# Start-up staging of the eight small embedding tables and the first-layer weights: new staging places, with the zero fill, loads and hi/lo splits reordered around them

A Trainium2 kernel in raw Bass, reviewed for correctness before it was run.

## The reference

~~~python
import numpy as np
import jax
import jax.numpy as jnp
def _softmax(x, axis=-1):
    return jax.nn.softmax(x, axis=axis)
def _gelu(x):
    return jax.nn.gelu(x, approximate=True)
def _silu(x):
    return jax.nn.silu(x)
def _sigmoid(x):
    return jax.nn.sigmoid(x)
def _layernorm(x, axis=-1, eps=1e-05):
    m = jnp.mean(x, axis=axis, keepdims=True)
    v = jnp.var(x, axis=axis, keepdims=True)
    return (x - m) / jnp.sqrt(v + eps)
def _scatter_add(tgt, idx, src, axis=0):
    return tgt.at[idx].add(src)
def _segment_sum(src, seg, n):
    return jax.ops.segment_sum(src, seg, n)
kernel_name = 'mk_dlrm_tower_d1_rec_r8_925222'
def setup_inputs(seed: int=0):
    np.random.seed(seed)
    _w = jnp.asarray
    def _rec_inputs():
        import jax
        import jax.numpy as jnp
        _tk = jax.random.key(seed)
        ids = jnp.stack([jax.random.randint(jax.random.fold_in(_tk, 200 + f), (2048,), 0, v, jnp.int32) for f, v in enumerate([1250, 1250, 125000, 12500, 12500, 12500, 1000, 12500, 1250, 12500, 1000, 12500, 1000, 12500, 1000, 1250, 1000, 1000, 1000, 1000, 1250, 1250, 1000, 12500, 1250, 1250])], axis=1)
        tbl_0 = 0.05 * jax.random.normal(jax.random.fold_in(_tk, 500 + 0), (1250, 128), jnp.float32)
        tbl_1 = 0.05 * jax.random.normal(jax.random.fold_in(_tk, 500 + 1), (1250, 128), jnp.float32)
        tbl_2 = 0.05 * jax.random.normal(jax.random.fold_in(_tk, 500 + 2), (125000, 128), jnp.float32)
        tbl_3 = 0.05 * jax.random.normal(jax.random.fold_in(_tk, 500 + 3), (12500, 128), jnp.float32)
        tbl_4 = 0.05 * jax.random.normal(jax.random.fold_in(_tk, 500 + 4), (12500, 128), jnp.float32)
        tbl_5 = 0.05 * jax.random.normal(jax.random.fold_in(_tk, 500 + 5), (12500, 128), jnp.float32)
        tbl_6 = 0.05 * jax.random.normal(jax.random.fold_in(_tk, 500 + 6), (1000, 128), jnp.float32)
        tbl_7 = 0.05 * jax.random.normal(jax.random.fold_in(_tk, 500 + 7), (12500, 128), jnp.float32)
        tbl_8 = 0.05 * jax.random.normal(jax.random.fold_in(_tk, 500 + 8), (1250, 128), jnp.float32)
        tbl_9 = 0.05 * jax.random.normal(jax.random.fold_in(_tk, 500 + 9), (12500, 128), jnp.float32)
        tbl_10 = 0.05 * jax.random.normal(jax.random.fold_in(_tk, 500 + 10), (1000, 128), jnp.float32)
        tbl_11 = 0.05 * jax.random.normal(jax.random.fold_in(_tk, 500 + 11), (12500, 128), jnp.float32)
        tbl_12 = 0.05 * jax.random.normal(jax.random.fold_in(_tk, 500 + 12), (1000, 128), jnp.float32)
        tbl_13 = 0.05 * jax.random.normal(jax.random.fold_in(_tk, 500 + 13), (12500, 128), jnp.float32)
        tbl_14 = 0.05 * jax.random.normal(jax.random.fold_in(_tk, 500 + 14), (1000, 128), jnp.float32)
        tbl_15 = 0.05 * jax.random.normal(jax.random.fold_in(_tk, 500 + 15), (1250, 128), jnp.float32)
        tbl_16 = 0.05 * jax.random.normal(jax.random.fold_in(_tk, 500 + 16), (1000, 128), jnp.float32)
        tbl_17 = 0.05 * jax.random.normal(jax.random.fold_in(_tk, 500 + 17), (1000, 128), jnp.float32)
        tbl_18 = 0.05 * jax.random.normal(jax.random.fold_in(_tk, 500 + 18), (1000, 128), jnp.float32)
        tbl_19 = 0.05 * jax.random.normal(jax.random.fold_in(_tk, 500 + 19), (1000, 128), jnp.float32)
        tbl_20 = 0.05 * jax.random.normal(jax.random.fold_in(_tk, 500 + 20), (1250, 128), jnp.float32)
        tbl_21 = 0.05 * jax.random.normal(jax.random.fold_in(_tk, 500 + 21), (1250, 128), jnp.float32)
        tbl_22 = 0.05 * jax.random.normal(jax.random.fold_in(_tk, 500 + 22), (1000, 128), jnp.float32)
        tbl_23 = 0.05 * jax.random.normal(jax.random.fold_in(_tk, 500 + 23), (12500, 128), jnp.float32)
        tbl_24 = 0.05 * jax.random.normal(jax.random.fold_in(_tk, 500 + 24), (1250, 128), jnp.float32)
        tbl_25 = 0.05 * jax.random.normal(jax.random.fold_in(_tk, 500 + 25), (1250, 128), jnp.float32)
        _rk = jax.random.fold_in(_tk, 7)
        r_bottom_output = -0.000520686 + 1.00062 * jax.random.normal(jax.random.fold_in(_rk, 101), (2048, 128), jnp.float32)
        W_top1 = 0.0456912 * jax.random.normal(jax.random.fold_in(_tk, 801), (479, 512), jnp.float32)
        W_top2 = 0.0441942 * jax.random.normal(jax.random.fold_in(_tk, 802), (512, 256), jnp.float32)
        W_top3 = 0.0625 * jax.random.normal(jax.random.fold_in(_tk, 803), (256, 1), jnp.float32)
        b_top1 = jnp.zeros((512,), jnp.float32)
        b_top2 = jnp.zeros((256,), jnp.float32)
        return (r_bottom_output, ids, tbl_0, tbl_1, tbl_2, tbl_3, tbl_4, tbl_5, tbl_6, tbl_7, tbl_8, tbl_9, tbl_10, tbl_11, tbl_12, tbl_13, tbl_14, tbl_15, tbl_16, tbl_17, tbl_18, tbl_19, tbl_20, tbl_21, tbl_22, tbl_23, tbl_24, tbl_25, W_top1, b_top1, W_top2, b_top2, W_top3)
    r_bottom_output, ids, tbl_0, tbl_1, tbl_2, tbl_3, tbl_4, tbl_5, tbl_6, tbl_7, tbl_8, tbl_9, tbl_10, tbl_11, tbl_12, tbl_13, tbl_14, tbl_15, tbl_16, tbl_17, tbl_18, tbl_19, tbl_20, tbl_21, tbl_22, tbl_23, tbl_24, tbl_25, W_top1, b_top1, W_top2, b_top2, W_top3 = _rec_inputs()
    def _L0_rec_setup():
        import jax, jax.numpy as jnp
        import numpy as np
        NUM_FEATURES = 27
        _TRIU_I, _TRIU_J = np.triu_indices(NUM_FEATURES, k=1)
        key = jax.random.key(seed)
        k1, k2 = jax.random.split(key)
        bottom_output = jax.random.normal(k1, (2048, 128), dtype=jnp.float32)
        embeddings = jax.random.normal(k2, (2048, 26, 128), dtype=jnp.float32)
        return {'bottom_output': bottom_output, 'embeddings': embeddings}
    _L0_rec_all = _L0_rec_setup()
    _L0_rec_in = {k: v for k, v in _L0_rec_all.items() if k in ()}
    del _L0_rec_all
    return {'r_bottom_output': r_bottom_output, 'ids': ids, 'tbl_0': tbl_0, 'tbl_1': tbl_1, 'tbl_2': tbl_2, 'tbl_3': tbl_3, 'tbl_4': tbl_4, 'tbl_5': tbl_5, 'tbl_6': tbl_6, 'tbl_7': tbl_7, 'tbl_8': tbl_8, 'tbl_9': tbl_9, 'tbl_10': tbl_10, 'tbl_11': tbl_11, 'tbl_12': tbl_12, 'tbl_13': tbl_13, 'tbl_14': tbl_14, 'tbl_15': tbl_15, 'tbl_16': tbl_16, 'tbl_17': tbl_17, 'tbl_18': tbl_18, 'tbl_19': tbl_19, 'tbl_20': tbl_20, 'tbl_21': tbl_21, 'tbl_22': tbl_22, 'tbl_23': tbl_23, 'tbl_24': tbl_24, 'tbl_25': tbl_25, 'W_top1': W_top1, 'b_top1': b_top1, 'W_top2': W_top2, 'b_top2': b_top2, 'W_top3': W_top3}
def reference(r_bottom_output, ids, tbl_0, tbl_1, tbl_2, tbl_3, tbl_4, tbl_5, tbl_6, tbl_7, tbl_8, tbl_9, tbl_10, tbl_11, tbl_12, tbl_13, tbl_14, tbl_15, tbl_16, tbl_17, tbl_18, tbl_19, tbl_20, tbl_21, tbl_22, tbl_23, tbl_24, tbl_25, W_top1, b_top1, W_top2, b_top2, W_top3):
    import jax
    import jax.numpy as jnp
    def _L0_rec_ref(bottom_output, embeddings):
        import jax, jax.numpy as jnp
        import numpy as np
        NUM_FEATURES = 27
        _TRIU_I, _TRIU_J = np.triu_indices(NUM_FEATURES, k=1)
        all_emb = jnp.concatenate([bottom_output[:, None, :], embeddings], axis=1)
        gram = jnp.einsum('bfd,bgd->bfg', all_emb, all_emb)
        return gram[:, _TRIU_I, _TRIU_J]
    e = jnp.stack([tbl_0[ids[:, 0]], tbl_1[ids[:, 1]], tbl_2[ids[:, 2]], tbl_3[ids[:, 3]], tbl_4[ids[:, 4]], tbl_5[ids[:, 5]], tbl_6[ids[:, 6]], tbl_7[ids[:, 7]], tbl_8[ids[:, 8]], tbl_9[ids[:, 9]], tbl_10[ids[:, 10]], tbl_11[ids[:, 11]], tbl_12[ids[:, 12]], tbl_13[ids[:, 13]], tbl_14[ids[:, 14]], tbl_15[ids[:, 15]], tbl_16[ids[:, 16]], tbl_17[ids[:, 17]], tbl_18[ids[:, 18]], tbl_19[ids[:, 19]], tbl_20[ids[:, 20]], tbl_21[ids[:, 21]], tbl_22[ids[:, 22]], tbl_23[ids[:, 23]], tbl_24[ids[:, 24]], tbl_25[ids[:, 25]]], axis=1)
    z = _L0_rec_ref(r_bottom_output, e)
    z = z.reshape(z.shape[0], -1)
    h = jnp.concatenate([z, r_bottom_output], axis=1)
    h = jnp.maximum(h @ W_top1 + b_top1, 0.0)
    h = jnp.maximum(h @ W_top2 + b_top2, 0.0)
    y = h @ W_top3
    return y
_drawn_inputs = setup_inputs
def setup_inputs(seed=0):
    import zlib
    import numpy as np
    out = dict(_drawn_inputs(seed))
    spreads = {'b_top1': (0.0, 0.1), 'b_top2': (0.0, 0.1)}
    factors = {}
    for name, (base, spread) in spreads.items():
        noise = np.random.default_rng([zlib.crc32(name.encode()), seed]).standard_normal(out[name].shape)
        drawn = base * np.exp(spread * noise) if base else spread * noise
        out[name] = jnp.asarray(drawn.astype(out[name].dtype))
    for name, factor in factors.items():
        out[name] = (out[name] * factor).astype(out[name].dtype)
    return out
~~~

## The kernel before

This version passed the check below.

~~~python
from contextlib import ExitStack
import concourse.bass as bass
from concourse import mybir
LOOKED_UP = 8
def choose_tables(rows):
    small = sorted(sorted(range(len(rows)), key=lambda t: (rows[t], t))[:LOOKED_UP])
    return [t for t in range(len(rows)) if t not in small], small
def pack_groups(places):
    wanted = {7: 24, 5: 18}
    groups, start = [], 0
    for k in range(places // 3):
        height = min(wanted.get(k, 3 * k + 2), places - 1)
        groups.append((start, height, [j for j in range(3 * k, 3 * k + 3) if j > 0]))
        start += height
    return groups
def pair_order(places, features):
    def row(i, j):
        a, b = sorted((features[i], features[j]))
        return a * places - a * (a + 1) // 2 + b - a - 1
    order = []
    for _, _, cols in pack_groups(places):
        for i in range(cols[-1]):
            order += [row(i, j) for j in cols if j > i]
    return order
def dlrm_tower(nc, bottom, ids, id_rows, tables, small_tables, w1, w1_bottom, b1, w2, b2, w3, y_out):
    f32, f32r, i32 = mybir.dt.float32, mybir.dt.float32r, mybir.dt.int32
    ACT = mybir.ActivationFunctionType
    ALU = mybir.AluOpType
    BATCH, D = bottom.shape
    P = 128
    TILE = P
    HALVES = 2
    UNIT = TILE * HALVES
    UNITS = BATCH // UNIT
    SLOTS = 2 * HALVES
    H1, H2 = w1.shape[1], w2.shape[1]
    N1, N2 = H1 // P, H2 // P
    GATHERED, K = len(tables), len(small_tables)
    E = GATHERED + 1
    PLACES = E + K
    FB = 4
    TURNS = -(-E // FB)
    EVAC = HALVES * TURNS + K
    J = PLACES - 1
    ROWS = small_tables[0].shape[0]
    RCH = 8
    RP = ROWS // RCH
    assert RP * RCH == ROWS and RP <= P and all(t.shape[0] == ROWS for t in small_tables)
    HOT = 4
    PIECES = K * RCH // HOT
    RING = 4
    assert RCH == 2 * HOT and PIECES % RING == 0
    Q = 4
    QP = P // Q
    XB = 16
    BANKS = UNIT // Q // XB
    QX = UNIT // Q
    GROUPS = pack_groups(PLACES)
    PACK = 3
    CHUNKS = PACK + 1
    assert sum(h for _, h, _ in GROUPS) == P
    PACKS = Q * len(GROUPS)
    TURNED = 3
    assert EVAC % TURNED == 0
    ctx = ExitStack()
    with ctx:
        def sb(name, shape, dt):
            return ctx.enter_context(nc.sbuf_tensor(name, shape, dt))
        def pb(name, shape):
            return ctx.enter_context(nc.psum_tensor(name, shape, f32))
        def sem(name):
            return ctx.enter_context(nc.semaphore(name))
        emb = [sb(f"emb{s}", [P, E, D], f32) for s in range(SLOTS)]
        idx = [sb(f"idx{s}", [P, GATHERED], i32) for s in range(SLOTS)]
        xt = sb("xt", [P, UNIT, PLACES], f32)
        tab_hi = sb("tab_hi", [RP, K, RCH * D], f32r)
        tab_lo = sb("tab_lo", [RP, K, RCH * D], f32r)
        id_bc = sb("id_bc", [P, K, UNIT], i32)
        hot = sb("hot", [RP, RING, HOT, UNIT], f32r)
        row_i = sb("row_i", [P, RCH], i32)
        gram_sb = sb("gram_sb", [P, J, QX], f32)
        pairs = sb("pairs", [P, Q, PACK, QX], f32)
        pairs_hi = sb("pairs_hi", [P, PACK, UNIT], f32r)
        pairs_lo = sb("pairs_lo", [P, PACK, UNIT], f32r)
        bot_hi = sb("bot_hi", [P, UNIT], f32r)
        bot_lo = sb("bot_lo", [P, UNIT], f32r)
        w1_hi = sb("w1_hi", [P, CHUNKS, H1], f32r)
        w1_lo = sb("w1_lo", [P, CHUNKS, H1], f32r)
        w2_hi = sb("w2_hi", [P, N1, H2], f32r)
        w2_lo = sb("w2_lo", [P, N1, H2], f32r)
        w3_sb = sb("w3_sb", [P, N2], f32)
        b1_sb = sb("b1_sb", [P, N1], f32)
        b2_sb = sb("b2_sb", [P, N2], f32)
        h1_f = sb("h1_f", [P, 2, UNIT], f32)
        h1_hi = sb("h1_hi", [P, N1, UNIT], f32r)
        h1_lo = sb("h1_lo", [P, N1, UNIT], f32r)
        h2_sb = sb("h2_sb", [P, N2, UNIT], f32)
        y_sb = h2_sb[0:1, 0, :]
        ident = sb("ident", [P, P], f32)
        def stage(tensor, at, width):
            flat = tensor.rearrange("p a b -> p (a b)")
            return flat[:, at:at + width]
        w1_stage = stage(emb[3][:, :, :], 0, PACK * H1)
        bottom_stage = stage(emb[3][:, :, :], PACK * H1, H1)
        w2_stage = stage(emb[2][:, :, :], 0, N1 * H2)
        TAB = RCH * D
        IN_XT = 5
        spots = ([stage(xt[:, :, :], n * TAB, TAB) for n in range(IN_XT)]
                 + [stage(emb[1][:, :, :], 0, TAB), stage(gram_sb[:, :, :], 0, TAB),
                    stage(emb[2][:, :, :], N1 * H2, TAB)])
        assert K == len(spots) and N1 * H2 + TAB <= E * D
        tab_stage = [spot[0:RP, :] for spot in spots]
        turned = pb("turned", [P, TURNED, FB * P])
        grams = pb("grams", [P, 2, 512])
        layer = pb("layer", [P, 2, 512])
        row_of = pb("row_of", [P, 512])
        gathered = [[sem(f"gathered{s}_{g}") for g in range(TURNS)] for s in range(SLOTS)]
        idx_in = [sem(f"idx_in{s}") for s in range(SLOTS)]
        bottom_in = [sem(f"bottom_in{s}") for s in range(SLOTS)]
        stage_zero = sem("stage_zero")
        tab_in = [sem(f"tab_in{t}") for t in range(K)]
        w1_in = sem("w1_in")
        w2_in = sem("w2_in")
        small_in = sem("small_in")
        tab_hi_done = sem("tab_hi_done")
        tab_split = sem("tab_split")
        w_hi_done = sem("w_hi_done")
        w_split = sem("w_split")
        pad_zero = sem("pad_zero")
        ident_zero = sem("ident_zero")
        ident_ready = sem("ident_ready")
        rows_made = sem("rows_made")
        rows_ready = sem("rows_ready")
        tile_begun = sem("tile_begun")
        ids_in = sem("ids_in")
        hot_ready = sem("hot_ready")
        hot_first_used = sem("hot_first_used")
        turned_ready = sem("turned_ready")
        looked_up = sem("looked_up")
        xt_ready = sem("xt_ready")
        bot_hi_ready = sem("bot_hi_ready")
        bot_lo_ready = sem("bot_lo_ready")
        gram_ready = sem("gram_ready")
        gram_out = [sem("gram_out_by_scalar"), sem("gram_out_by_vector")]
        packed = sem("packed")
        packed_by_pool = sem("packed_by_pool")
        pairs_hi_ready = sem("pairs_hi_ready")
        pairs_lo_ready = sem("pairs_lo_ready")
        layer1_done = sem("layer1_done")
        h1_hi_ready = sem("h1_hi_ready")
        h1_f_ready = sem("h1_f_ready")
        h1_lo_ready = sem("h1_lo_ready")
        layer2_done = sem("layer2_done")
        h2_ready = sem("h2_ready")
        layer3_done = sem("layer3_done")
        y_ready = sem("y_ready")
        y_stored = sem("y_stored")
        y_free = sem("y_free")
        block = ctx.enter_context(nc.Block())
        def places_of(g):
            return range(g * FB, min((g + 1) * FB, E))
        def first(u):
            return isinstance(u, int) and u == 0
        def last_unit(u):
            return isinstance(u, int) and u == UNITS - 1
        LOOKS = [("look", None, t) for t in range(K)]
        TURN0, TURN1 = ([("turn", h, g) for g in range(TURNS)] for h in range(HALVES))
        ITEMS = []
        for n in range(K):
            ITEMS.append(LOOKS[n])
            if n < TURNS:
                ITEMS.append(TURN0[n])
            else:
                ITEMS += TURN1[2 * (n - TURNS):2 * (n - TURNS) + 2]
        AHEAD = 5
        EARLY = [item for item in ITEMS if item not in TURN1]
        def over_units(engine, step, apart=1):
            pairs_of_units = (UNITS - 1 - apart) // 2
            step(0, 0)
            with engine.Fori(0, pairs_of_units) as v:
                step(v * 2 + 1, 1)
                step(v * 2 + 2, 0)
            for u in range(1 + 2 * pairs_of_units, UNITS):
                step(u, u % 2)
        def fills_of(u):
            if not last_unit(u):
                return [(range(Q), n * XB) for n in range(BANKS)]
            return [(tiles, n * XB) for tiles in (range(0, Q // 2), range(Q // 2, Q)) for n in range(BANKS)]
        def copy_gram(engine, copy, u, n):
            tiles, at = fills_of(u)[n]
            rows = slice(tiles[0] * QP, (tiles[-1] + 1) * QP)
            engine.wait_ge(gram_ready, u * BANKS + n + 1)
            copy(gram_sb[rows, :, at:at + XB],
                 grams[rows, n % 2, 0:XB * J].rearrange("p (x j) -> p j x", j=J)).then_inc(gram_out[n % 2], 1)
        def send_packs(engine, numbers, done):
            for number in numbers:
                (start, height, cols), q = GROUPS[number // Q], number % Q
                engine.dma_start(
                    pairs[start:start + height, q, PACK - len(cols):PACK, :].rearrange("p c x -> p (c x)"),
                    gram_sb[q * QP:q * QP + height, cols[0] - 1:cols[-1], :].rearrange("p j x -> p (j x)"),
                ).then_inc(done, 16)
        def all_packed(engine, u):
            by_pool = len(POOL_PACKS) * 16 if last_unit(u) else 0
            engine.wait_ge(packed, (u + 1) * PACKS * 16 - by_pool)
            if by_pool:
                engine.wait_ge(packed_by_pool, by_pool)
        FIRST_PACKS, SECOND_PACKS = ([n for n in range(PACKS) if n % Q in tiles]
                                     for tiles in ((0, 1), (2, 3)))
        POOL_PACKS = SECOND_PACKS[1::5] + SECOND_PACKS[3::5]
        SP_PACKS = [n for n in SECOND_PACKS if n not in POOL_PACKS]
        @block.sync
        def _(sp):
            def load_tile(t, s):
                sp.dma_start(idx[s][:, :], ids[bass.ds(t * TILE, TILE), :]).then_inc(idx_in[s], 16)
                sp.dma_start(emb[s][:, 0, :], bottom[bass.ds(t * TILE, TILE), :]).then_inc(bottom_in[s], 16)
            sp.sem_inc(y_free, 1)
            load_tile(0, 0)
            sp.dma_start(id_bc[:, :, :], id_rows[:, 0:UNIT].partition_broadcast(P)).then_inc(ids_in, 16)
            for t in range(K):
                sp.dma_start(tab_stage[t], small_tables[t].rearrange("(p c) d -> p (c d)", c=RCH))\
                  .then_inc(tab_in[t], 16)
            sp.dma_start(w2_stage.rearrange("p (k n) -> p k n", k=N1),
                         w2.rearrange("(k p) n -> p k n", p=P)).then_inc(w2_in, 16)
            sp.dma_start(bottom_stage, w1_bottom).then_inc(w1_in, 16)
            sp.dma_start(b1_sb[:, :], b1).then_inc(small_in, 16)
            sp.dma_start(b2_sb[:, :], b2).then_inc(small_in, 16)
            sp.dma_start(w3_sb[:, :], w3).then_inc(small_in, 16)
            sp.wait_ge(tab_split, IN_XT + 1)
            load_tile(1, 1)
            sp.wait_ge(stage_zero, 1)
            at = 0
            for start, _, cols in GROUPS:
                c0 = PACK - len(cols)
                whole, width = cols[0], len(cols)
                sp.dma_start(w1_stage[start:start + whole, c0 * H1:PACK * H1],
                             w1[at:at + whole * width, :].rearrange("(i c) n -> i (c n)", c=width))\
                  .then_inc(w1_in, 16)
                at += whole * width
                for i in range(cols[0], cols[-1]):
                    n = cols[-1] - i
                    sp.dma_start(w1_stage[start + i:start + i + 1, (PACK - n) * H1:PACK * H1],
                                 w1[at:at + n, :].rearrange("(a c) n -> a (c n)", a=1)).then_inc(w1_in, 16)
                    at += n
            sp.wait_ge(tab_split, K)
            sp.wait_ge(w_split, 1)
            load_tile(2, 2)
            sp.wait_ge(w_split, 2)
            load_tile(3, 3)
            def step(u, par):
                more = not isinstance(u, int) or u + 2 < UNITS
                if more:
                    sp.wait_ge(turned_ready, u * HALVES * TURNS + TURNS)
                    load_tile((u + 2) * HALVES, par * HALVES)
                    sp.wait_ge(turned_ready, (u + 1) * HALVES * TURNS)
                    load_tile((u + 2) * HALVES + 1, par * HALVES + 1)
                if not first(u):
                    sp.wait_ge(pairs_lo_ready, u * PACK)
                for by in gram_out:
                    sp.wait_ge(by, (u + 1) * (BANKS // 2))
                if last_unit(u):
                    send_packs(sp, FIRST_PACKS, packed)
                    for by in gram_out:
                        sp.wait_ge(by, (u + 2) * (BANKS // 2))
                    send_packs(sp, SP_PACKS, packed)
                else:
                    send_packs(sp, range(PACKS), packed)
                if not first(u):
                    store(u - 1)
            def store(u):
                sp.wait_ge(y_ready, u + 1)
                sp.dma_start(y_out[bass.ds(u * UNIT, UNIT), :].rearrange("b c -> c b"), y_sb)\
                  .then_inc(y_stored, 16)
                sp.wait_ge(y_stored, (u + 1) * 16)
                sp.sem_inc(y_free, 1)
            over_units(sp, step, apart=3)
            store(UNITS - 1)
        @block.gpsimd
        def _(pool):
            pool.memset(ident[:, :], 0.0).then_inc(ident_zero, 1)
            pool.wait_ge(ident_zero, 1)
            pool.affine_select(out=ident[:, :], in_=ident[:, :], compare_op=ALU.not_equal, fill=1.0,
                               base=0, pattern=[[-1, P]], channel_multiplier=1).then_inc(ident_ready, 1)
            pool.iota(row_i[:, :], pattern=[[1, RCH]], base=0, channel_multiplier=RCH).then_inc(rows_made, 1)
            with pool.Fori(0, UNITS // 2) as v:
                for s in range(SLOTS):
                    pool.wait_ge(idx_in[s], (v + 1) * 16)
                    pool.sem_inc(tile_begun, 1)
                    for g in range(TURNS):
                        for e in places_of(g):
                            if e == 0:
                                continue
                            pool.indirect_dma_start(
                                emb[s][:, e, :], None, tables[e - 1],
                                bass.IndirectOffsetOnAxis(ap=idx[s][:, e - 1:e], axis=0),
                            ).then_inc(gathered[s][g], 16)
            pool.wait_ge(pairs_lo_ready, (UNITS - 1) * PACK)
            for by in gram_out:
                pool.wait_ge(by, (UNITS + 1) * (BANKS // 2))
            send_packs(pool, POOL_PACKS, packed_by_pool)
        @block.scalar
        def _(act):
            def table_high(t):
                act.wait_ge(tab_in[t], 16)
                nc.scalar.activation(tab_hi[:, t, :], tab_stage[t], ACT.Copy).then_inc(tab_hi_done, 1)
            def w2_high():
                act.wait_ge(w2_in, 16)
                nc.scalar.activation(w2_hi[:, :, :].rearrange("p k n -> p (k n)"), w2_stage,
                                     ACT.Copy).then_inc(w_hi_done, 1)
            def w1_high():
                act.wait_ge(w1_in, (1 + sum(len(cols) for _, _, cols in GROUPS)) * 16)
                nc.scalar.activation(w1_hi[:, 0:PACK, :].rearrange("p c n -> p (c n)"), w1_stage,
                                     ACT.Copy).then_inc(w_hi_done, 1)
                nc.scalar.activation(w1_hi[:, PACK, :], bottom_stage, ACT.Copy).then_inc(w_hi_done, 1)
                act.wait_ge(small_in, 3 * 16)
            def to_xt(u, n, item):
                kind, h, k = item
                src = turned[:, n % TURNED, :]
                if kind == "turn":
                    act.wait_ge(turned_ready, (u * HALVES + h) * TURNS + k + 1)
                    e = places_of(k)
                    dst = xt[:, h * TILE:(h + 1) * TILE, e[0]:e[-1] + 1]
                    src = src[:, 0:len(e) * P].rearrange("p (e b) -> p b e", b=P)
                else:
                    act.wait_ge(looked_up, u * K + k + 1)
                    dst, src = xt[:, :, E + k], src[:, 0:UNIT]
                nc.scalar.activation(dst, src, ACT.Copy).then_inc(xt_ready, 1)
            def next_ids(u):
                act.wait_ge(hot_ready, (u + 1) * PIECES)
                act.dma_start(id_bc[:, :, :], id_rows[:, bass.ds((u + 1) * UNIT, UNIT)].partition_broadcast(P))\
                   .then_inc(ids_in, 16)
            def gram_copies(u, fills):
                for n in fills:
                    copy_gram(act, lambda out, x: nc.scalar.activation(out, x, ACT.Copy), u, n)
            def pairs_high(u):
                all_packed(act, u)
                for c in range(PACK):
                    nc.scalar.activation(pairs_hi[:, c, :].rearrange("p (q x) -> p q x", q=Q), pairs[:, :, c, :],
                                         ACT.Copy).then_inc(pairs_hi_ready, 1)
            def bottom_high(u):
                if not first(u):
                    act.wait_ge(layer1_done, u * N1)
                nc.scalar.activation(bot_hi[:, :], xt[:, :, 0], ACT.Copy).then_inc(bot_hi_ready, 1)
            def h1_high(u, parts):
                for n in parts:
                    if n >= 2:
                        act.wait_ge(h1_lo_ready, u * N1 + n - 1)
                    act.wait_ge(layer1_done, u * N1 + n + 1)
                    out = layer[:, n % 2, 0:UNIT]
                    nc.scalar.activation(h1_f[:, n % 2, :], out, ACT.Relu, bias=b1_sb[:, n:n + 1])\
                      .then_inc(h1_f_ready, 1)
                    nc.scalar.activation(h1_hi[:, n, :], out, ACT.Relu, bias=b1_sb[:, n:n + 1])\
                      .then_inc(h1_hi_ready, 1)
            def h2_out(u):
                act.wait_ge(y_free, u + 1)
                for m in range(N2):
                    act.wait_ge(layer2_done, u * N2 + m + 1)
                    nc.scalar.activation(h2_sb[:, m, :], layer[:, m % 2, 0:UNIT], ACT.Relu,
                                         bias=b2_sb[:, m:m + 1]).then_inc(h2_ready, 1)
            def y_row(u):
                act.wait_ge(layer3_done, u + 1)
                nc.scalar.activation(y_sb, layer[0:1, 0, 0:UNIT], ACT.Copy).then_inc(y_ready, 1)
            def next_item(u, n):
                if n == 0:
                    act.wait_ge(gram_ready, (u + 1) * BANKS)
                if n == 1:
                    act.wait_ge(bot_lo_ready, u + 1)
                to_xt(u + 1, n, ITEMS[n])
            def step(u, par):
                for n, item in enumerate(EARLY if last_unit(u) else ITEMS):
                    if n < AHEAD:
                        continue
                    if item == LOOKS[-1] and not last_unit(u):
                        next_ids(u)
                    to_xt(u, n, item)
                    if first(u) and item == LOOKS[5]:
                        w1_high()
                if not first(u):
                    pairs_high(u - 1)
                gram_copies(u, (0, 2))
                if last_unit(u):
                    for n, item in enumerate(TURN1):
                        to_xt(u, len(EARLY) + n, item)
                    gram_copies(u, (4, 6))
                    h1_high(u - 1, range(N1))
                    bottom_high(u)
                    h2_out(u - 1)
                    y_row(u - 1)
                    return
                if not first(u):
                    h1_high(u - 1, (0, 1))
                next_item(u, 0)
                if not first(u):
                    h1_high(u - 1, (2, 3))
                bottom_high(u)
                next_item(u, 1)
                next_item(u, 2)
                if not first(u):
                    h2_out(u - 1)
                next_item(u, 3)
                next_item(u, 4)
                if not first(u):
                    y_row(u - 1)
            for t in range(IN_XT):
                table_high(t)
            act.wait_ge(tab_split, IN_XT)
            to_xt(0, 0, ITEMS[0])
            to_xt(0, 1, ITEMS[1])
            table_high(5)
            to_xt(0, 2, ITEMS[2])
            to_xt(0, 3, ITEMS[3])
            table_high(6)
            table_high(7)
            to_xt(0, 4, ITEMS[4])
            w2_high()
            over_units(act, step)
            pairs_high(UNITS - 1)
            h1_high(UNITS - 1, range(N1))
            h2_out(UNITS - 1)
            y_row(UNITS - 1)
        @block.vector
        def _(dve):
            nc.vector.memset(w1_stage, 0.0).then_inc(stage_zero, 1)
            nc.vector.memset(pairs[:, :, :, :].rearrange("p q c x -> p (q c x)"), 0.0).then_inc(pad_zero, 1)
            nc.vector.memset(grams[:, 0, :], 0.0).then_inc(pad_zero, 1)
            nc.vector.memset(grams[:, 1, :], 0.0).then_inc(pad_zero, 1)
            dve.wait_ge(rows_made, 1)
            nc.vector.tensor_copy(row_of[:, 0:RCH], row_i[:, :]).then_inc(rows_ready, 1)
            dve.wait_ge(rows_ready, 1)
            def one_hot(u, n):
                t, c = n * HOT // RCH, n * HOT % RCH
                before, unit = (n - RING, u) if n >= RING else (n - RING + PIECES, u - 1)
                if n == 0:
                    dve.wait_ge(ids_in, (u + 1) * 16)
                if not first(u) or before == n - RING:
                    used = looked_up if before % 2 else hot_first_used
                    dve.wait_ge(used, unit * K + before // 2 + 1)
                nc.vector.tensor_tensor(
                    hot[:, n % RING, :, :],
                    id_bc[0:RP, t, :].unsqueeze(1).broadcast_to([RP, HOT, UNIT]),
                    row_of[0:RP, c:c + HOT].unsqueeze(2).broadcast_to([RP, HOT, UNIT]),
                    ALU.is_equal).then_inc(hot_ready, 1)
            def table_low(t):
                dve.wait_ge(tab_hi_done, t + 1)
                nc.vector.tensor_tensor(tab_lo[:, t, :], tab_stage[t], tab_hi[:, t, :].bitcast(f32),
                                        ALU.subtract).then_inc(tab_split, 1)
            one_hot(0, 0)
            one_hot(0, 1)
            table_low(0)
            table_low(1)
            one_hot(0, 2)
            one_hot(0, 3)
            for t in range(2, IN_XT):
                table_low(t)
            for t in range(2, K):
                if t >= IN_XT:
                    table_low(t)
                one_hot(0, 2 * t)
                one_hot(0, 2 * t + 1)
            dve.wait_ge(w_hi_done, 1)
            nc.vector.tensor_tensor(
                w2_lo[:, :, :].rearrange("p k n -> p (k n)"), w2_stage,
                w2_hi[:, :, :].rearrange("p k n -> p (k n)").bitcast(f32), ALU.subtract).then_inc(w_split, 1)
            def w1_low():
                dve.wait_ge(w_hi_done, 3)
                nc.vector.tensor_tensor(
                    w1_lo[:, 0:PACK, :].rearrange("p c n -> p (c n)"), w1_stage,
                    w1_hi[:, 0:PACK, :].rearrange("p c n -> p (c n)").bitcast(f32), ALU.subtract)
                nc.vector.tensor_tensor(w1_lo[:, PACK, :], bottom_stage, w1_hi[:, PACK, :].bitcast(f32),
                                        ALU.subtract).then_inc(w_split, 1)
                dve.wait_ge(small_in, 3 * 16)
            def gram_copies(u, fills):
                for n in fills:
                    copy_gram(dve, nc.vector.tensor_copy, u, n)
            def pairs_low(u):
                all_packed(dve, u)
                for c in range(PACK):
                    dve.wait_ge(pairs_hi_ready, u * PACK + c + 1)
                    nc.vector.tensor_tensor(
                        pairs_lo[:, c, :].rearrange("p (q x) -> p q x", q=Q), pairs[:, :, c, :],
                        pairs_hi[:, c, :].rearrange("p (q x) -> p q x", q=Q).bitcast(f32),
                        ALU.subtract).then_inc(pairs_lo_ready, 1)
            def bottom_low(u):
                dve.wait_ge(bot_hi_ready, u + 1)
                nc.vector.tensor_tensor(bot_lo[:, :], xt[:, :, 0], bot_hi[:, :].bitcast(f32),
                                        ALU.subtract).then_inc(bot_lo_ready, 1)
            def h1_low(u, parts):
                for n in parts:
                    dve.wait_ge(h1_f_ready, u * N1 + n + 1)
                    dve.wait_ge(h1_hi_ready, u * N1 + n + 1)
                    nc.vector.tensor_tensor(h1_lo[:, n, :], h1_f[:, n % 2, :], h1_hi[:, n, :].bitcast(f32),
                                            ALU.subtract).then_inc(h1_lo_ready, 1)
            def one_hots(u, pieces):
                for n in pieces:
                    one_hot(u, n)
            def step(u, par):
                if first(u):
                    w1_low()
                else:
                    one_hots(u, range(6, PIECES))
                    pairs_low(u - 1)
                gram_copies(u, (1, 3))
                if last_unit(u):
                    gram_copies(u, (5, 7))
                    h1_low(u - 1, range(N1))
                    bottom_low(u)
                    return
                one_hots(u + 1, (0, 1))
                if not first(u):
                    h1_low(u - 1, (0, 1))
                one_hots(u + 1, (2, 3))
                if not first(u):
                    h1_low(u - 1, (2, 3))
                bottom_low(u)
                one_hots(u + 1, (4, 5))
            over_units(dve, step)
            pairs_low(UNITS - 1)
            h1_low(UNITS - 1, range(N1))
        @block.tensor
        def _(pe):
            pe.wait_ge(ident_ready, 1)
            pe.wait_ge(pad_zero, 3)
            def turn(u, par, n, h, g):
                s = par * HALVES + h
                if g == 0:
                    pe.wait_ge(bottom_in[s], (u - par) * 8 + 16)
                e = places_of(g)
                pe.wait_ge(gathered[s][g], ((u - par) * 8 + 16) * len([x for x in e if x]))
                for k, place in enumerate(e):
                    last = nc.tensor.transpose(turned[:, n % TURNED, k * P:(k + 1) * P],
                                               emb[s][:, place, :], ident[:, :])
                last.then_inc(turned_ready, 1)
            def look_up(u, n, t):
                out = turned[:, n % TURNED, 0:UNIT]
                if first(u):
                    pe.wait_ge(tab_split, t + 1)
                for c in range(RCH):
                    piece = (t * RCH + c) // HOT
                    if c % HOT == 0:
                        pe.wait_ge(hot_ready, u * PIECES + piece + 1)
                    for tab in (tab_hi, tab_lo):
                        last = nc.tensor.matmul(
                            out, tab[:, t, c * D:(c + 1) * D],
                            hot[:, piece % RING, c % HOT, :],
                            start=(c == 0 and tab is tab_hi), stop=(c == RCH - 1 and tab is tab_lo))
                    if c % HOT == HOT - 1 and c < RCH - 1:
                        last.then_inc(hot_first_used, 1)
                last.then_inc(looked_up, 1)
            def three_passes(out, terms):
                n = 0
                for whi, wlo, xhi, xlo in terms:
                    for w, x in ((whi, xhi), (wlo, xhi), (whi, xlo)):
                        last = nc.tensor.matmul(out, w, x, start=(n == 0), stop=(n == 3 * len(terms) - 1))
                        n += 1
                return last
            def layer1(u, parts):
                for n in parts:
                    layer1_part(u, n)
            def layer1_part(u, n):
                if first(u) and n == 0:
                    pe.wait_ge(w_split, 2)
                if n == 0:
                    pe.wait_ge(bot_lo_ready, u + 1)
                    pe.wait_ge(pairs_lo_ready, (u + 1) * PACK)
                if n >= 2:
                    pe.wait_ge(h1_hi_ready, u * N1 + n - 1)
                cols = slice(n * P, (n + 1) * P)
                terms = [(w1_hi[:, c, cols], w1_lo[:, c, cols], pairs_hi[:, c, :], pairs_lo[:, c, :])
                         for c in range(PACK)]
                terms.append((w1_hi[:, PACK, cols], w1_lo[:, PACK, cols], bot_hi[:, :], bot_lo[:, :]))
                three_passes(layer[:, n % 2, 0:UNIT], terms).then_inc(layer1_done, 1)
            def layer2(u):
                pe.wait_ge(h1_lo_ready, (u + 1) * N1)
                for m in range(N2):
                    cols = slice(m * P, (m + 1) * P)
                    terms = [(w2_hi[:, k, cols], w2_lo[:, k, cols], h1_hi[:, k, :], h1_lo[:, k, :])
                             for k in range(N1)]
                    three_passes(layer[:, m % 2, 0:UNIT], terms).then_inc(layer2_done, 1)
            def layer3(u):
                pe.wait_ge(h2_ready, (u + 1) * N2)
                for m in range(N2):
                    last = nc.tensor.matmul(layer[0:1, 0, 0:UNIT], w3_sb[:, m:m + 1], h2_sb[:, m, :],
                                            start=(m == 0), stop=(m == N2 - 1))
                last.then_inc(layer3_done, 1)
            def gram(u, fills):
                for n in fills:
                    if not first(u) or n >= 2:
                        pe.wait_ge(gram_out[n % 2], u * (BANKS // 2) + n // 2)
                    tiles, at = fills_of(u)[n]
                    for x in range(XB):
                        for q in tiles:
                            b = q * QX + at + x
                            last = nc.tensor.matmul(
                                grams[QP * q:QP * q + J, n % 2, x * J:(x + 1) * J],
                                xt[:, b, 0:J], xt[:, b, 1:PLACES], start=True, stop=True)
                    last.then_inc(gram_ready, 1)
            def to_xt(u, par, n, item):
                kind, h, k = item
                if not first(u) or n >= TURNED:
                    pe.wait_ge(xt_ready, u * EVAC + n - TURNED + 1)
                if kind == "turn":
                    turn(u, par, n, h, k)
                else:
                    look_up(u, n, k)
            def step(u, par):
                for n, item in enumerate(EARLY if last_unit(u) else ITEMS):
                    if n >= AHEAD:
                        to_xt(u, par, n, item)
                if last_unit(u):
                    pe.wait_ge(xt_ready, u * EVAC + len(EARLY))
                    gram(u, range(BANKS))
                    for n, item in enumerate(TURN1):
                        to_xt(u, par, len(EARLY) + n, item)
                    pe.wait_ge(xt_ready, (u + 1) * EVAC)
                    gram(u, range(BANKS, 2 * BANKS))
                    layer1(u - 1, range(N1))
                    layer2(u - 1)
                    layer3(u - 1)
                    return
                pe.wait_ge(xt_ready, (u + 1) * EVAC)
                gram(u, range(BANKS))
                if first(u):
                    pe.wait_ge(small_in, 3 * 16)
                    for n in range(AHEAD):
                        to_xt(u + 1, 1 - par, n, ITEMS[n])
                    return
                layer1(u - 1, (0, 1))
                to_xt(u + 1, 1 - par, 0, ITEMS[0])
                layer1(u - 1, (2, 3))
                to_xt(u + 1, 1 - par, 1, ITEMS[1])
                to_xt(u + 1, 1 - par, 2, ITEMS[2])
                layer2(u - 1)
                to_xt(u + 1, 1 - par, 3, ITEMS[3])
                to_xt(u + 1, 1 - par, 4, ITEMS[4])
                layer3(u - 1)
            for n in range(AHEAD):
                to_xt(0, 0, n, ITEMS[n])
            over_units(pe, step)
            layer1(UNITS - 1, range(N1))
            layer2(UNITS - 1)
            layer3(UNITS - 1)
TABLES = 26
def kernel(**inputs):
    import numpy as np
    import concourse.bacc as bacc
    from concourse.bass_utils import run_bass_kernel_spmd
    nc = bacc.Bacc("TRN2", target_bir_lowering=False, num_devices=1)
    arrays = {}
    def give(name, a):
        a = np.ascontiguousarray(a)
        arrays[name] = a
        return nc.dram_tensor(name, a.shape, mybir.dt.from_np(a.dtype), kind="ExternalInput").ap()
    def columns(a):
        return np.asarray(a).reshape(-1, 128).T
    large, small = choose_tables([inputs[f"tbl_{t}"].shape[0] for t in range(TABLES)])
    features = [0] + [t + 1 for t in large + small]
    places = len(features)
    order = pair_order(places, features)
    ids, w1 = np.asarray(inputs["ids"]), np.asarray(inputs["W_top1"])
    bottom = give("bottom", inputs["r_bottom_output"])
    y = nc.dram_tensor("y", (bottom.shape[0], 1), mybir.dt.float32, kind="ExternalOutput").ap()
    dlrm_tower(
        nc, bottom,
        give("ids_large", ids[:, large]),
        give("ids_small", ids[:, small].T),
        [give(f"tbl_{t}", inputs[f"tbl_{t}"]) for t in large],
        [give(f"tbl_{t}", inputs[f"tbl_{t}"]) for t in small],
        give("w1_pairs", w1[order]),
        give("w1_bottom", w1[len(order):]),
        give("b_top1", columns(inputs["b_top1"])),
        give("w_top2", inputs["W_top2"]),
        give("b_top2", columns(inputs["b_top2"])),
        give("w_top3", columns(inputs["W_top3"])),
        y)
    r = run_bass_kernel_spmd(nc, [arrays], core_ids=[0])
    return r.results[0]["y"]
~~~

## The change

The change shortens start-up. Only three tables, not five, are staged inside `xt`, so the first evacuation into `xt` can begin after three splits. Two tables move to `emb[3]`, where the first-layer weights are staged later. The zero fill of `w1_stage` and the bottom-weight load therefore move behind those two splits, and the scalar engine takes the high half of W1 after the last lookup of the first unit.

~~~diff
--- before.py
+++ after.py
@@ -103,13 +103,14 @@
         w1_stage = stage(emb[3][:, :, :], 0, PACK * H1)
         bottom_stage = stage(emb[3][:, :, :], PACK * H1, H1)
         w2_stage = stage(emb[2][:, :, :], 0, N1 * H2)
         TAB = RCH * D
-        IN_XT = 5
+        IN_XT = 3
         spots = ([stage(xt[:, :, :], n * TAB, TAB) for n in range(IN_XT)]
-                 + [stage(emb[1][:, :, :], 0, TAB), stage(gram_sb[:, :, :], 0, TAB),
+                 + [stage(emb[1][:, :, :], 0, TAB), stage(emb[3][:, :, :], 0, TAB),
+                    stage(emb[3][:, :, :], TAB, TAB), stage(gram_sb[:, :, :], 0, TAB),
                     stage(emb[2][:, :, :], N1 * H2, TAB)])
-        assert K == len(spots) and N1 * H2 + TAB <= E * D
+        assert K == len(spots) and N1 * H2 + TAB <= E * D and 2 * TAB <= E * D
         tab_stage = [spot[0:RP, :] for spot in spots]
         turned = pb("turned", [P, TURNED, FB * P])
         grams = pb("grams", [P, 2, 512])
         layer = pb("layer", [P, 2, 512])
@@ -220,15 +221,15 @@
                 sp.dma_start(tab_stage[t], small_tables[t].rearrange("(p c) d -> p (c d)", c=RCH))\
                   .then_inc(tab_in[t], 16)
             sp.dma_start(w2_stage.rearrange("p (k n) -> p k n", k=N1),
                          w2.rearrange("(k p) n -> p k n", p=P)).then_inc(w2_in, 16)
-            sp.dma_start(bottom_stage, w1_bottom).then_inc(w1_in, 16)
             sp.dma_start(b1_sb[:, :], b1).then_inc(small_in, 16)
             sp.dma_start(b2_sb[:, :], b2).then_inc(small_in, 16)
             sp.dma_start(w3_sb[:, :], w3).then_inc(small_in, 16)
             sp.wait_ge(tab_split, IN_XT + 1)
             load_tile(1, 1)
             sp.wait_ge(stage_zero, 1)
+            sp.dma_start(bottom_stage, w1_bottom).then_inc(w1_in, 16)
             at = 0
             for start, _, cols in GROUPS:
                 c0 = PACK - len(cols)
                 whole, width = cols[0], len(cols)
@@ -371,9 +372,9 @@
                         continue
                     if item == LOOKS[-1] and not last_unit(u):
                         next_ids(u)
                     to_xt(u, n, item)
-                    if first(u) and item == LOOKS[5]:
+                    if first(u) and item == LOOKS[-1]:
                         w1_high()
                 if not first(u):
                     pairs_high(u - 1)
                 gram_copies(u, (0, 2))
@@ -399,17 +400,18 @@
                 next_item(u, 3)
                 next_item(u, 4)
                 if not first(u):
                     y_row(u - 1)
-            for t in range(IN_XT):
+            for t in range(4):
                 table_high(t)
             act.wait_ge(tab_split, IN_XT)
             to_xt(0, 0, ITEMS[0])
+            table_high(4)
             to_xt(0, 1, ITEMS[1])
             table_high(5)
             to_xt(0, 2, ITEMS[2])
+            table_high(6)
             to_xt(0, 3, ITEMS[3])
-            table_high(6)
             table_high(7)
             to_xt(0, 4, ITEMS[4])
             w2_high()
             over_units(act, step)
@@ -418,9 +420,8 @@
             h2_out(UNITS - 1)
             y_row(UNITS - 1)
         @block.vector
         def _(dve):
-            nc.vector.memset(w1_stage, 0.0).then_inc(stage_zero, 1)
             nc.vector.memset(pairs[:, :, :, :].rearrange("p q c x -> p (q c x)"), 0.0).then_inc(pad_zero, 1)
             nc.vector.memset(grams[:, 0, :], 0.0).then_inc(pad_zero, 1)
             nc.vector.memset(grams[:, 1, :], 0.0).then_inc(pad_zero, 1)
             dve.wait_ge(rows_made, 1)
@@ -448,13 +449,16 @@
             table_low(0)
             table_low(1)
             one_hot(0, 2)
             one_hot(0, 3)
-            for t in range(2, IN_XT):
-                table_low(t)
             for t in range(2, K):
-                if t >= IN_XT:
+                if t in (2, 4):
                     table_low(t)
+                    table_low(t + 1)
+                elif t > 5:
+                    table_low(t)
+                if t == 4:
+                    nc.vector.memset(w1_stage, 0.0).then_inc(stage_zero, 1)
                 one_hot(0, 2 * t)
                 one_hot(0, 2 * t + 1)
             dve.wait_ge(w_hi_done, 1)
             nc.vector.tensor_tensor(
~~~

## The check

The check is the build for the chip, then a run in the instruction-level simulator with its race detector on. The run must end, and the outputs must be finite and agree with the reference within bounds. The ways it can end:

A. it passes
B. a data race: two accesses to the same memory (SBUF, PSUM or DRAM) that nothing orders, a PSUM bank conflict among them
C. a semaphore race: a wait that different increments can meet, or an increment or clear that is not ordered with a wait and can change what the wait sees
D. deadlock or hang: instructions wait on each other for ever, whether the build finds the cycle, the simulator stops, or the run times out
E. NaN or inf turns up in an output or on the way
F. wrong values: finite, but they differ from the reference by more than the check allows
G. a read of memory that was never written or still holds another tile's data, or an access out of bounds
H. the build refuses the kernel: no space, an operand or instruction that the hardware rules do not allow, or a check of the builder such as low-precision accumulation
I. the chip stops the program with an error

## The review, before the run

**Layout.** The spots are `xt` 0–3071 (tables 0–2), `emb[1]` (3), `emb[3]` 0–1023 and 1024–2047 (4, 5), `gram_sb` (6) and `emb[2]` 1024–2047 (7). That is eight, and 2·1024 ≤ 19·128 = 2432, so the assert holds. Tables 6 and 7 keep their old places. No allocation changes.

**xt.** The first write waits on `act.wait_ge(tab_split, IN_XT)`, now 3. DVE splits tables in order 0..7, and each `table_low` waits on `tab_hi_done`. Three therefore means both readers of every `xt` spot have finished. Safe.

**emb[1].** `sp.wait_ge(tab_split, IN_XT + 1)` is now 4, which covers table 3. Gathers into that slot wait on `idx_in[1]`, raised by a load issued after this wait. Safe.

**emb[3].** This is the new overlap. `w1_stage` is 0–1535 and `bottom_stage` 1536–2047, so together they lie over tables 4 and 5.
- The table DMAs finish before `table_high` through `tab_in`. Both ACT reads precede `table_low(4)` and `table_low(5)` through `tab_hi_done`.
- The memset follows those two on DVE and raises `stage_zero`. SP waits for it before the bottom load, which was moved below that wait, and before every pair-weight load.
- `load_tile(3, 3)` still waits for `w_split` 2.
- SP's wait of 4 on `tab_split` does not itself cover table 5. `stage_zero` covers it only if DVE finishes in order. The old code already relies on this: the first write in `w1_low` has no increment of its own, yet PE waits only on `w_split`.

**Least trusted place.** `table_low(5)` reads `emb[3]` and the next DVE instruction, `nc.vector.memset(w1_stage, 0.0)`, overwrites part of it with no wait between. This is write-after-read on one engine. The PSUM page of the Trainium skill gives the vector queue as strict FIFO, and its VectorE page warns about same-engine read-after-write. Here the earlier instruction reads and the later one writes, so an in-order engine is safe. A detector that demanded a semaphore for every same-engine conflict would report it, and the passing version has no identical pair to settle this.

**Deadlock, unit 0.** Items run L0, T0, L1, T1, L2, T2, L3, T3, L4, T4, L5, and so on.
- `table_low(3)` needs `tab_hi_done` 4, which ACT reaches without waiting on PE.
- `one_hot(0,4..7)` need lookups 0 and 1. These use splits 0–1 and pieces 0–3, all made earlier. PE items 0–2 wait on no evacuation.
- `table_low(4)` needs ACT past `to_xt(0,0)`: lookup 0 and three splits, both done. `table_low(5)` needs ACT past the first turn, which needs only tile 0's gathers and its bottom load.
- `one_hot(0,8..9)` need lookup 2: `xt_ready` 2, split 3 and pieces 4–5. All are available.
- `one_hot(0,10..11)` need lookup 3: `xt_ready` 4, which ACT reaches after `table_high(6)` without DVE, and split 4.
- Pieces 12–15 need lookups 4 and 5, hence splits 5 and 6, already made by `t == 4`. `table_low(6)` and `table_low(7)` wait for high halves that ACT issues before `to_xt(0,4)`.
- `w1_high` now follows L7. Before it, ACT needs `hot_ready` 16 and `looked_up` 8. DVE has then made all pieces and splits and blocks only in `w2_low` or `w1_low`. SP needs only `stage_zero` for the W1 loads, so no cycle closes.

**Counts.** `w1_in` still gets 1 + Σlen(cols) loads. `tab_split` gets 8 and `w_hi_done` gets 3. `stage_zero` gets one increment, `pad_zero` three. No semaphore has a new second producer.

**Uninitialised reads and values.** The memset covers 128 partitions by 1536 columns before the pair rows land. The bottom load fills its 512 columns. Tables use 125 partitions on both sides. Table order, hi/lo arithmetic and lookup indices are unchanged. `small_in` is still awaited before the biases are used.

**gram_sb.** Table 6's split precedes lookup 6, hence `gram_ready` and the first Gram copy. Safe.

Chances: A 79%, B 12%, C 1%, D 3%, E 1%, F 2%, G 1%, H 1%, I 0%.

Forecast: A.

## The result

The version failed with a data race.

~~~text
RaceCondition: Single-core race (core 0)
WRITE(emb3) without proper synchronization with prior op READ(emb3) which is DVE instruction #17, but this WRITE is only synchronized with DVE instructions through #11.
Prior Instruction I-1238 : DVE TensorTensor wait:S[tab_hi_done]>=5 out=[dt.float32r@tab_lo_set+4096:[[8192, 125], [1, 1024]]] in=[dt.float32@emb3_set:[[2432, 125], [1, 1024]], dt.float32@tab_hi_set+4096:[[8192, 125], [1, 1024]]] op=AluOpType.subtract  update:S[tab_split]++1
Current Instruction I-1241 : DVE Memset out=[dt.float32@emb3_set:[[2432, 128], [1, 1536]]] mode=Const constant=0  update:S[stage_zero]++1
~~~

## The repair

A later version passed the same check. Against the failing version:

~~~diff
--- before.py
+++ after.py
@@ -457,6 +457,7 @@
                 elif t > 5:
                     table_low(t)
                 if t == 4:
+                    dve.wait_ge(tab_split, t + 2)
                     nc.vector.memset(w1_stage, 0.0).then_inc(stage_zero, 1)
                 one_hot(0, 2 * t)
                 one_hot(0, 2 * t + 1)
~~~

## Why

**The fault.** Tables 4 and 5 are now staged in `emb[3]`, at columns 0–1023 and 1024–2047. `w1_stage` is columns 0–1535 of the same tensor. The zero fill was the first DVE instruction and had no earlier reader of that memory. The change puts it behind `table_low(4)` and `table_low(5)`, which read it, with nothing between:

`nc.vector.memset(w1_stage, 0.0).then_inc(stage_zero, 1)`

This is a write after a read on one engine. The detector does not take the order in DVE's queue as proof that an earlier instruction has finished. It wants a semaphore path from the read's completion to the write.

**The numbers.** Counting DVE's compute instructions from one:
- 1–3 are the three remaining memsets and 4 is the copy into `row_of`.
- 5–6 are `one_hot` pieces 0 and 1, and 7–8 are `table_low(0)` and `table_low(1)`.
- 9–10 are pieces 2 and 3.
- 11–12 are `table_low(2)` and `table_low(3)`.
- 13–16 are pieces 4 to 7.
- 17–18 are `table_low(4)` and `table_low(5)`, and 19 is the memset.

Number 17 fits the message: the prior read waits for `tab_hi_done` 5, reads `emb3_set` at offset 0 and writes `tab_lo_set+4096`, which is table 4.

Number 11 fits as well. What DVE knows of its own completions returns through other engines. ACT passes `act.wait_ge(tab_split, IN_XT)`, now 3, which vouches for `table_low(2)`, number 11. ACT then issues `table_high(4)` and `table_high(5)`, whose `tab_hi_done` increments DVE awaits.

The other route back, through the lookups that `one_hot` pieces 6 and 7 wait for, reaches only piece 3, number 10. So the memset is ordered after number 11 and no further, and number 17 is open.

By the same arithmetic number 18, `table_low(5)`, is open too. Its read shares columns 1024–1535 with the memset. The tool printed only one pair.

**What was ordered.** ACT's reads of the two spots are covered, because `table_low(4)` and `table_low(5)` wait for `tab_hi_done` 5 and 6. Only DVE's own reads lacked an edge.

**The repair.** One line does it: `dve.wait_ge(tab_split, t + 2)`. It stands under `if t == 4`, so the value is 6. Only `table_low` raises `tab_split`, once per table and in order, so 6 means that the splits of tables 0 to 5 have completed. Both reads of `emb[3]` then precede the memset.

The wait cannot block for ever. The increments it needs belong to instructions earlier in DVE's own queue, and the repaired version passed.

The line adds a real ordering edge; it does not hide the access from the check. The bottom load stands behind the split of table 5, whose spot covers `bottom_stage`, since SP waits for `stage_zero`.

The rest of the change stayed as it was and passed: three tables in `xt`, the reordered `table_high` calls, the later `w1_high` and the moved bottom load.

**Not settled.** The run does not show whether the detector would have reported the bottom load against `table_low(5)` next, since only the first failure is printed.

## On a chip

Nothing shown establishes harm on a chip. The Trainium skill's page "VectorE: DVE Perf Modes" says that a Vector instruction which is not held may start before the earlier one has finished, and it measures stale data for a same-engine read after a write. It reports no measurement of a write overtaking an earlier read, so a wrong low half of table 4 or 5 is neither shown nor ruled out.

## The review in hindsight

The review found the place and named the very outcome: "A detector that demanded a semaphore for every same-engine conflict would report it". It then gave B 12% and forecast A.

The step that went wrong is "Here the earlier instruction reads and the later one writes, so an in-order engine is safe." It assumed that issue order counts as completion. The review's remark on `w1_low` was about something else, SP's wait on `stage_zero`, and it was right there: a later increment vouches for an earlier instruction to another engine. It says nothing of when the next DVE instruction may start.

The code held better evidence. DVE waits for itself with `dve.wait_ge(rows_ready, 1)` directly after the copy into `row_of`, and Pool waits for its own memset with `pool.wait_ge(ident_zero, 1)`. Those pairs are not write after read, but they show that in those places same-engine order was not left to the queue. Where DVE reuses `gram_sb` after `table_low(6)`, a path runs through lookup 6, `xt_ready` and `gram_ready`. The new pair had neither a wait nor such a path.

The review was right on layout, counts, deadlock and ACT's reads; the repaired version left all of that alone and passed.

## What to carry to other kernels

When a fill or load is moved behind new readers of the same memory, list the readers on its own engine as well as those on the others. In hand-synchronised code this race detector does not accept the order of an engine's compute instructions in its queue as protection for a write after a read. Trace which of the engine's own completions it has learnt, directly or through other engines' semaphores, and compare that instruction number with the last reader's. If it falls short, add a wait that cannot be met until every one of those readers has completed; here the last reader already raised a semaphore that could be used.
